# A change to a kernel

A Trainium2 kernel in raw Bass. Each change is traced through the code before it is run; then its result is given, and at the end why.

## The inputs

From the reference program:

~~~python
kernel_name = 'mk_early_fusion_d2_tok_img256_r4_02622d'
~~~

The reference program's inputs, by name, type and shape:

~~~text
x: float32 [8, 3, 64, 64]
txt: float32 [8, 77, 64]
L0_tok_ln1_g: float32 [192]
L0_tok_ln1_b: float32 [192]
L0_tok_W1: float32 [192, 64]
L0_tok_b1: float32 [64]
L0_tok_ln2_g: float32 [64]
L0_tok_ln2_b: float32 [64]
L0_tok_Wp1: float32 [64, 64]
L0_tok_bp1: float32 [64]
L0_tok_lnp_g: float32 [64]
L0_tok_lnp_b: float32 [64]
L0_tok_Wp2: float32 [64, 64]
L0_tok_bp2: float32 [64]
L0_attn_ln_g: float32 [64]
L0_attn_ln_b: float32 [64]
L0_attn_w_qkv: float32 [64, 768]
L0_attn_w_out: float32 [256, 64]
L0_attn_b_out: float32 [64]
L0_attn_res_kernel: float32 [8, 1, 33, 1]
L0_ffn_Wr: float32 [64, 8]
L0_ffn_br: float32 [8]
L0_ffn_ln_g: float32 [8, 64]
L0_ffn_ln_b: float32 [8, 64]
L0_ffn_W1: float32 [8, 64, 256]
L0_ffn_b1: float32 [8, 256]
L0_ffn_W2: float32 [8, 256, 64]
L0_ffn_b2: float32 [8, 64]
L1_attn_e: float32 [4, 512, 64]
L1_attn_p: float32 [512, 64]
L1_attn_ln_scale: float32 [64]
L1_attn_W_q: float32 [8, 64, 64]
L1_attn_W_k: float32 [8, 64, 64]
L1_attn_W_v: float32 [8, 64, 64]
L1_attn_W_o: float32 [64, 512]
L1_attn_gamma: float32 [1, 8, 1, 1]
L1_ffn_sW1: float32 [64, 64]
L1_ffn_sb1: float32 [64]
L1_ffn_sW2: float32 [64, 128]
L1_ffn_sb2: float32 [128]
L1_ffn_sW3: float32 [128, 64]
L1_ffn_sb3: float32 [64]
L1_ffn_eW1: float32 [4, 64, 128]
L1_ffn_eb1: float32 [4, 128]
L1_ffn_eW2: float32 [4, 128, 64]
L1_ffn_eb2: float32 [4, 64]
L1_ffn_eW3: float32 [4, 64, 64]
L1_ffn_eb3: float32 [4, 64]
L1_ffn_gW: float32 [64, 4]
L1_ffn_gb: float32 [4]
~~~

## The kernel

This version passes the check below. Parts that the changes do not touch are left out, as marked.

~~~python
from contextlib import ExitStack
import numpy as np
import concourse.bass as bass
from concourse import mybir
F32 = mybir.dt.float32
F32R = mybir.dt.float32r
ALU = mybir.AluOpType
ACT = mybir.ActivationFunctionType
AX = mybir.AxisListType
B = 8
D = 64
NI = 64
NX = 77
COPIES = 3
N = COPIES * NI + NX
LM = 128
PAD = -N % LM
GRP = (N + PAD) // LM
ZL = PAD // GRP
NL = LM - ZL + 1
U = NI + NX + 1
UT = U // 2
KP = 96
UL = U + KP
H = 8
# ... lines 26 to 30 left out
NP = 270
TT = 90
# ... lines 33 to 36 left out
PF = 192
E0 = 8
EH = 256
E1 = 4
ROOT = float(np.sqrt(ZL))
C_ID, C_CEN, C_AVG, C_AVP, C_D, C_NS, C_IOTA, C_EPS, C_EPS2, C_DV, C_KW, C_II, C_SEL = (
    0, 128, 192, 320, 448, 539, 571, 579, 580, 581, 582, 584, 648)
C_W = 648 + E0 // 2 * 128
# ... lines 45 to 68 left out
V_B1, V_G2, V_B2, V_BP1, V_GP, V_BP, V_BP2, V_GA, V_BA, V_BO, V_LS, V_SB1 = range(12)
V_FG, V_FB = 12, 20
V_W = 28
W_P1, W_P2, W_QKV, W_R, W_G, W_S1, W_S2, W_E1, W_Q, W_K, W_VT, W_OT, W_F1 = (
    0, 64, 128, 896, 904, 908, 972, 1100, 1612, 2124, 2636, 3148, 3660)
W_W = 3660 + E0 * EH
Y_S1, Y_S2, Y_E1, Y_Q, Y_K, Y_F1, Y_VO = 0, 64, 192, 704, 1216, 1728, 1728 + E0 * EH
Y_W = Y_VO + H * D
X_B1, X_SB2, X_EB1, X_EB2, X_GAM, X_GAR, X_BR, X_GB, X_KD, X_S3, X_E2, X_E3, X_WVT, X_WO, X_F2, X_B2, X_SB3, X_EB3 = (
    0, 16, 17, 21, 23, 31, 33, 41, 45, 111, 175, 431, 687, 943, 1071, 2095, 2099, 2100)
X_W = 2102
LOOP1 = ["n_proj", "n_qk", "n_score", "n_max", "n_sub", "n_exp", "n_z", "n_e0", "n_a", "n_cs", "n_c1", "n_cm"]
LOOP2 = ["f_x", "f_xw", "f_as", "f_pq", "f_pk", "f_v", "f_s3", "f_s1", "f_t3", "f_w", "f_t1", "f_q", "f_ka", "f_kd",
         "f_vu", "f_m3", "f_sub3", "f_mm1", "f_sub1", "f_e3", "f_e1", "f_p3", "f_z3", "f_r3", "f_w0", "f_z1", "f_e10",
# ... lines 83 to 89 stand in the diff
        def sb(name, shape, dt=F32):
            return ctx.enter_context(nc.sbuf_tensor(name, shape, dt))
        sems = {}
        def sem(name):
            if name not in sems:
                sems[name] = nc.alloc_semaphore(name=name)
            return sems[name]
        def phase_over():
            done = [sems.pop(name) for name in list(sems) if name != "loaded"]
            nc.clear_and_free_semaphores(done)
            nc.all_engine_barrier()
        PS = ctx.enter_context(nc.psum_tensor("PS", [128, 8, 512], F32))
        CO = sb("CO", [128, C_W])
        VE = sb("VE", [128, V_W])
        MA = sb("MA", [128, W_W])
        WI = sb("WI", [128, X_W])
        W1A = sb("W1A", [128, D])
        W1B = sb("W1B", [D, D])
        G1A = sb("G1A", [128, 2])
        G1B = sb("G1B", [D, 2])
# ... lines 110 to 115 stand in the diff
        RC = sb("RC", [NL, 1])
        RCK = sb("RCK", [NL, 1])
# ... lines 118 to 125 left out
        XAP = fs("XAP", [KP, B, UL])
# ... lines 127 to 129 left out
        s_load = sem("loaded")
        def col(t, c, p=128, n=1):
            return t[0:p, c:c + n]
        def at(i, n, k):
            return i * n + (k + 1)
# ... lines 135 to 140 stand in the diff
        def batches(eng, body):
            with eng.Fori(0, B // 2 - 1) as i:
                body(i, 0, True)
# ... lines 144 to 149 stand in the diff
            eng.wait_ge(s_load, 16)
        def ln_pe(pe, tag, src, ready, chunks, width):
# ... lines 152 to 173 left out
        def ln_dve(dve, tag, chunks, width, outs):
            k = len(outs)
            for p in range(chunks // 2):
                for n, dst in enumerate(outs):
# ... lines 178 to 181 left out
                    for o in range(2):
                        half = slice(o * D, (o + 1) * D)
                        nc.vector.tensor_tensor(dst(2 * p + o), PS[half, p, 0:width], LST[half, p, n, 0:width],
                                                ALU.mult).then_inc(sem(tag + "_done"), 1)
        S = ExitStack()
        def ts(name, shape, dt=F32):
            return S.enter_context(nc.sbuf_tensor(name, shape, dt))
        XA0 = ts("XA0", [128, 512])
        XA1 = ts("XA1", [D, 512])
# ... lines 191 to 193 left out
        XQ1 = ts("XQ1", [D, 512])
# ... lines 195 to 200 stand in the diff
        WOK = ts("WOK", [128, 2, (TAPS + 1) * D])
        TS = B * NI
# ... lines 203 to 219 stand in the diff
                sp.dma_start(flat[D:128, 0:B * CW - 1], flat[0:D, 1:B * CW]).then_inc(sem("seq_shift"), 16)
# ... lines 221 to 228 stand in the diff
                act.wait_ge(sem("p_var"), 1)
                nc.scalar.activation(XS[:, :], PS[:, 1, :], ACT.Sqrt, bias=col(CO, C_EPS)).then_inc(sem("p_std"), 1)
                ln_act(act, "t2", 2, TS // 2, [False])
                ln_act(act, "tp", 2, TS // 2, [False])
# ... lines 233 to 251 stand in the diff
                                         XAP[D:KP, :, :], XAP[0:D, :, U - 1:U + 1], XAP[0:D, :, U + NL:UL],
                                         AA[D:KP, :, :, :], HT[0:D, :, N:NP], HT[D:KP, :, :],
# ... lines 254 to 256 left out
                pool.wait_ge(sem("wides"), 16)
                for t in range(2):
                    wo = WI[:, X_WO + t * D:X_WO + (t + 1) * D].unsqueeze(1).broadcast_to([128, TAPS, D])
                    kd = WI[:, X_KD + t * TAPS:X_KD + (t + 1) * TAPS].unsqueeze(2).broadcast_to([128, TAPS, D])
# ... lines 261 to 280 stand in the diff
                nc.gpsimd.tensor_copy(WH[:, Y_VO:Y_W], wvo).then_inc(sem("w_high"), 1)
                pool.wait_ge(sem("w_high"), 4)
# ... lines 283 to 289 stand in the diff
                pe.wait_ge(sem("p_sq"), 1)
# ... lines 291 to 296 stand in the diff
                ln_pe(pe, "t2", half_tk, (sem("tok1_b"), 1), 2, TS // 2)
                pe.wait_ge(sem("t2_aff"), 1)
                pe.wait_ge(sem("mats"), 16)
                nc.tensor.matmul(PS[0:D, 3, :], MA[0:D, W_P1:W_P1 + D], TN[:, :], start=True, stop=True).then_inc(sem("tok2"), 1)
                ln_pe(pe, "tp", half_tk, (sem("tok2_b"), 1), 2, TS // 2)
# ... lines 302 to 327 stand in the diff
                dve.wait_ge(sem("p_mean"), 1)
                v.tensor_tensor(XC0[:, :], XA0[:, :], PS[:, 0, :], ALU.subtract).then_inc(sem("p_cent"), 1)
                v.tensor_tensor(XC1[:, :], XA1[:, :], PS[0:D, 0, :], ALU.subtract).then_inc(sem("p_cent"), 1)
                dve.wait_ge(sem("p_std"), 1)
                v.reciprocal(XQ0[:, :], XS[:, :]).then_inc(sem("p_rstd"), 1)
                dve.wait_ge(sem("p_rstd"), 1)
# ... lines 334 to 339 stand in the diff
                v.tensor_scalar(TK[0:D, :], PS[0:D, 2, :], VE[0:D, V_B1:V_B1 + 1], None, ALU.add).then_inc(sem("tok1_b"), 1)
# ... lines 341 to 345 left out
                v.tensor_scalar(TK[0:D, :], PS[0:D, 3, :], VE[0:D, V_BP1:V_BP1 + 1], None, ALU.add).then_inc(sem("tok2_b"), 1)
# ... lines 347 to 356 left out
                dve.wait_ge(sem("a_done"), 8)
# ... lines 358 to 361 left out
                v.tensor_copy(XC[0:D, :, HALO:HALO + COPIES * NI].rearrange("p b (r n) -> p b r n", r=COPIES),
                              XAP[0:D, :, 0:NI].unsqueeze(2).broadcast_to([D, B, COPIES, NI])).then_inc(sem("seq_built"), 1)
                v.tensor_copy(XC[0:D, :, HALO + COPIES * NI:HALO + N], XAP[0:D, :, NI:NI + NX]).then_inc(sem("seq_built"), 1)
                dve.wait_ge(sem("seq_built"), 2)
                first = GRP - PAD % GRP
                v.tensor_reduce(XAP[0:D, :, U + 1:U + 2], XC[0:D, :, HALO:HALO + first], AX.X, ALU.add
                                ).then_inc(sem("pool_raw"), 1)
                v.tensor_reduce(XAP[0:D, :, U + 2:U + NL],
                                XC[0:D, :, HALO + first:HALO + N].rearrange("p b (j t) -> p b j t", t=GRP),
# ... lines 371 to 380 stand in the diff
        QL = ts("QL", [128, 4, KP])
# ... lines 382 to 386 left out
        with nc.Block() as block:
# ... lines 388 to 409 stand in the diff
                        need(pe, ("n_a", i * 2 + (o + 2)), ("n_cm", at(i, 2, o)))
                        for q in range(2):
                            last = nc.tensor.matmul(PS[0:NL, 4 + 2 * o + q, 0:4 * NL], CO[0:KP, C_D:C_D + NL],
                                                    AA[:, bass.ds(i * 2 + o, 1), 4 * q:4 * q + 4, :].rearrange("p a h n -> p (a h n)"),
                                                    start=True, stop=True)
# ... lines 415 to 426 stand in the diff
                score = PS[0:NL, 1:5, 0:2 * KP].rearrange("p r (k n) -> p r k n", k=2)[:, :, :, 0:NL]
                with dve.Fori(0, B) as i:
# ... lines 429 to 432 left out
                    v.tensor_tensor(DD[:, :, :].rearrange("p (k r) n -> p r k n", k=2), score,
                                    MX[:, :].rearrange("p (k r) -> p r k", k=2).unsqueeze(3).broadcast_to([NL, 4, 2, NL]),
                                    ALU.subtract).then_inc(sem("n_sub"), 1)
# ... lines 436 to 447 left out
                    v.tensor_tensor(AA[0:NL, i, :, :], EE[:, :, :], ZZ[:, 3, :].unsqueeze(2).broadcast_to([NL, H, NL]),
                                    ALU.mult).then_inc(sem("n_a"), 1)
                with dve.Fori(0, B // 2) as i:
                    for o in range(2):
# ... lines 452 to 455 left out
                        need(dve, ("n_c1", at(i, 2, o + 1)))
# ... lines 457 to 463 stand in the diff
# ... lines 464 to 467 left out
        S = ExitStack()
# ... lines 469 to 497 left out
        with nc.Block() as block:
            @block.sync
            def _(sp):
                started(sp, LOOP2)
                sp.sem_inc(sem("f_started"), 1)
            @block.tensor
            def _(pe):
# ... lines 505 to 579 left out
                def body(i, o, ahead):
# ... lines 581 to 613 left out
                    for h in range(H):
                        r, hh = h % 4, h // 4
# ... lines 616 to 633 left out
            def _(act):
                def front(i, o, k):
                    a = o % 2
                    if k == 0:
# ... lines 638 to 641 left out
                        for r in (2, 3):
                            rows = slice(32 * r, 32 * r + 32)
# ... lines 644 to 722 left out
            def _(dve):
                v = nc.vector
                def front(i, o, k):
                    a = o % 2
                    if k == 0:
                        need(dve, ("f_pk", atb("f_pk", i, o, 1, 1)))
                        for r in (0, 1):
                            rows = slice(32 * r, 32 * r + 32)
# ... lines 731 to 830 left out
        XM = sb("XM", [128, B + 1, NP], F32R)
        XR = sb("XR", [D, B, NP])
        XN = sb("XN", [D, B, NP])
        WR = sb("WR", [TT, B * NT, E0])
        WT = sb("WT", [128, B, NP], F32R)
        def chunk(t, c, p=D):
            return t[0:p, :, :].rearrange("p b n -> p (b n)")[:, CH * c:CH * (c + 1)]
# ... lines 838 to 860 left out
        def router_dve(dve, tag, bias, n, gates):
            v = nc.vector
            K = B * NT
# ... lines 864 to 868 left out
            wide = lambda x: x.unsqueeze(2).broadcast_to([TT, K, n])
# ... lines 870 to 903 left out
        def split_pool(pool, tag, src, done):
            for c in range(NCH):
                pool.wait_ge(sem(tag + "_done"), done(c))
                nc.gpsimd.tensor_copy(chunk(XM, c), chunk(src, c)).then_inc(sem(tag + "_high"), 1)
                pool.wait_ge(sem(tag + "_high"), c + 1)
                nc.gpsimd.tensor_tensor(XM[D:128, :, :].rearrange("p b n -> p (b n)")[:, CH * c:CH * (c + 1)],
                                        chunk(src, c), chunk(XM, c), ALU.subtract).then_inc(sem(tag + "_low"), 1)
                pool.wait_ge(sem(tag + "_low"), c + 1)
        RL, RD, RT, R1, R2, RE = (sb(n, [TT, B * NT, E0]) for n in ("RL", "RD", "RT", "R1", "R2", "RE"))
        RM = sb("RM", [TT, 3, B * NT])
        CH = 360
        NCH = B * NP // CH
# ... lines 916 to 920 left out
                def _(pe):
                    for c in range(NCH):
                        nc.tensor.matmul(PS[0:D, c, 0:CH], CO[:, C_II:C_II + D], chunk(t, c, 128),
                                         start=True, stop=True).then_inc(sem("halves"), 1)
                @block.vector
                def _(dve):
                    for c in range(NCH):
                        dve.wait_ge(sem("halves"), c + 1)
                        nc.vector.tensor_tensor(chunk(HT, c), PS[0:D, c, 0:CH], chunk(HT, c), ALU.add)
# ... lines 930 to 932 left out
            def _(pe):
                ln_pe(pe, "b", lambda c: chunk(HT, c, KP), (s_load, 16), NCH, CH)
                router_pe(pe, "r", MA[0:D, W_R:W_R + E0], E0, (sem("b_done"), 2 * NCH))
                router_turn(pe, "r", E0)
            @block.gpsimd
            def _(pool):
                nc.gpsimd.memset(WT[:, :, :].bitcast(F32), 0.0).then_inc(sem("clear"), 1)
                pool.wait_ge(sem("clear"), 1)
                nc.gpsimd.memset(XM[:, B, :].bitcast(F32), 0.0).then_inc(sem("clear"), 1)
                pool.wait_ge(sem("clear"), 2)
                split_pool(pool, "b", XN, lambda c: 4 * (c // 2) + 2 + c % 2 + 1)
            @block.scalar
            def _(act):
                ln_act(act, "b", NCH, CH, [False, True])
                act.wait_ge(sem("clear"), 1)
                router_act(act, "r", E0, False)
            @block.vector
            def _(dve):
                ln_dve(dve, "b", NCH, CH, [lambda c: chunk(XR, c), lambda c: chunk(XN, c)])
                router_dve(dve, "r", WI[0:TT, X_BR:X_BR + E0], E0, False)
        phase_over()
        S = ExitStack()
# ... lines 955 to 959 left out
        PAIRS = E0 // 2
        AHEAD = 4
        with nc.Block() as block:
            @block.sync
            def _(sp):
                started(sp, LOOP3)
                sp.sem_inc(sem("m_y"), PAIRS)
                sp.sem_inc(sem("m_started"), 1)
# ... lines 968 to 970 left out
            def _(pe):
# ... lines 972 to 979 left out
                with pe.Fori(0, B) as i:
                    for q in range(PAIRS):
# ... lines 982 to 995 left out
# ... lines 996 to 1001 stand in the diff
                        nc.scalar.activation(GE[:, j, :], PS[:, j % AHEAD, 0:NP], ACT.Gelu, bias=FB1[:, j:j + 1]
                                             ).then_inc(sem("m_g"), 1)
            @block.vector
            def _(dve):
                v = nc.vector
                with dve.Fori(0, B) as i:
                    for q in range(PAIRS):
                        need(dve, ("m_w", at(i, PAIRS, q + 1)))
                        v.tensor_copy(WB[:, q % 2, :], PS[:, 6 + q % 2, 0:NP]).then_inc(sem("m_wb"), 1)
                        need(dve, ("m_wb", at(i, PAIRS, q + 1)), ("m_y", y_at(i, q + 1)), ("m_s", at(i, 3, 0 if q < 2 else 1)))
                        v.scalar_tensor_tensor(out=YW[:, q, :], in0=PS[:, 4 + q % 2, 0:NP],
                                               scalar=WI[:, X_B2 + q:X_B2 + q + 1], in1=WB[:, q % 2, :],
                                               op0=ALU.add, op1=ALU.mult).then_inc(sem("m_yw"), 1)
            @block.gpsimd
            def _(pool):
                with pool.Fori(0, B) as i:
                    for o in range(2):
                        need(pool, ("m_yw", at(i, PAIRS, 2 * o + 2)), ("m_s", at(i, 3, 0)))
                        nc.gpsimd.tensor_tensor(YS[:, o, :], YW[:, 2 * o, :], YW[:, 2 * o + 1, :], ALU.add
                                                ).then_inc(sem("m_s"), 1)
                    need(pool, ("m_s", at(i, 3, 2)))
                    nc.gpsimd.tensor_tensor(YA[:, i, :], YS[:, 0, :], YS[:, 1, :], ALU.add).then_inc(sem("m_s"), 1)
# ... lines 1024 to 1026 left out
        with nc.Block() as block:
            @block.tensor
            def _(pe):
                ln_pe(pe, "c", lambda c: chunk(HT, c, KP), (s_load, 16), NCH, CH)
# ... lines 1031 to 1042 stand in the diff
        XK = ts("XK", [128, NK], F32R)
        QR = ts("QR", [128, 2, H, NP])
        KA = ts("KA", [128, 2, H, NK])
        SQ = ts("SQ", [128, 4, NK])
        K2 = ts("K2", [128, 2, 2 * H + 2])
# ... lines 1048 to 1052 left out
        PAIRS = H // 2
        VT0, VT1, VLAST = PAIRS, PAIRS + 1, PAIRS + 2
        with nc.Block() as block:
            @block.sync
            def _(sp):
                started(sp, LOOP4)
                for name, count in FREE.items():
                    sp.sem_inc(sem(name), count)
# ... lines 1061 to 1073 stand in the diff
                    for k, w in enumerate((WH, WL)):
# ... lines 1075 to 1077 left out
                def front(i, o, s):
# ... lines 1079 to 1083 left out
                        split_product(PS[:, 5, 0:NP], Y_Q + s * 128, 128, XK[:, 0:NP]).then_inc(sem("d_q"), 1)
                        if s:
                            need(pe, ("d_sq", atb("d_sq", i, o, PAIRS, s)))
                        split_product(PS[:, 6, 0:NK], Y_K + s * 128, 128, XK[:, :]).then_inc(sem("d_k"), 1)
                    elif s == VT0:
                        need(pe, ("d_qa", atb("d_qa", i, o, PAIRS, PAIRS)))
                        split_product(PS[:, 5, :], Y_VO, H * D, XK[:, 0:128], True).then_inc(sem("d_v"), 1)
                    elif s == VT1:
                        need(pe, ("d_sq", atb("d_sq", i, o, PAIRS, PAIRS)))
                        split_product(PS[:, 6, :], Y_VO, H * D, XK[:, 128:256], True).then_inc(sem("d_v"), 1)
                    elif s == VLAST:
# ... lines 1095 to 1106 left out
                        last.then_inc(sem("d_v"), 1)
# ... lines 1108 to 1114 stand in the diff
                        if u < H:
# ... lines 1116 to 1122 left out
                        last.then_inc(sem("d_s"), 1)
                def body(i, o, ahead):
# ... lines 1125 to 1131 stand in the diff
                                                    EX[:, u % 3, t, :], start=u == 0, stop=u == UN - 1)
                        last.then_inc(sem("d_pv"), 1)
# ... lines 1134 to 1145 left out
                batches(pe, body)
# ... lines 1147 to 1163 stand in the diff
                        nc.scalar.activation(EX[:, u % 3, :, :], CL[:, u % 3, :, :], ACT.Exp,
                                             scale=NG[:, u:u + 1]).then_inc(sem("d_e"), 1)
                    else:
                        nc.scalar.activation(EX[:, u % 3, 0, :], CL[:, u % 3, 0, :], ACT.Exp, scale=NG[:, H:H + 1])
                        nc.scalar.activation(EX[:, u % 3, 1, :], CL[:, u % 3, 1, :], ACT.Exp,
                                             scale=NG[:, H + 1:H + 2]).then_inc(sem("d_e"), 1)
                def body(i, o, ahead):
                    for u in range(UN):
                        if u + 1 < UN:
                            exps(i, o, u + 1)
                        elif ahead:
                            exps(i, o + 1, 0)
# ... lines 1176 to 1182 stand in the diff
            @block.vector
            def _(dve):
                v = nc.vector
                def front(i, o, s):
                    a = o % 2
                    if s < PAIRS:
# ... lines 1189 to 1191 left out
                        last.then_inc(sem("d_ka"), 1)
                    elif s in (VT0, VT1):
                        need(dve, ("d_v", atb("d_v", i, o, 3, s - VT0 + 1)))
# ... lines 1195 to 1209 stand in the diff
                        need(dve, ("d_s", atb("d_s", i, o, 2 * UN, 2 * u + t + 1)),
                             ("d_e", atb("d_e", i, o, UN, u - 2)))
                        v.tensor_scalar(CL[:, u % 3, t, :], PS[:, bank, 0:NP], K2[:, a, c:c + 1], 0.0, ALU.add, ALU.max
                                        ).then_inc(sem("d_cl"), 1)
# ... lines 1214 to 1223 left out
                    v.tensor_tensor(mine, PS[0:D, 7 * o, 0:N], mine, ALU.add).then_inc(sem("d_half"), 1)
                    need(dve, ("d_half", atb("d_half", i, o, 1, 1)))
                    v.tensor_tensor(mine, PS[D:128, 7 * o, 0:N], mine, ALU.add).then_inc(sem("d_res"), 1)
# ... lines 1227 to 1236 left out
            def _(pe):
                ln_pe(pe, "d", lambda c: chunk(HT, c, KP), (s_load, 16), NCH, CH)
                router_pe(pe, "g", MA[0:D, W_G:W_G + E1], E1, (sem("d_done"), NCH))
                router_turn(pe, "g", E1)
            @block.gpsimd
            def _(pool):
                split_pool(pool, "d", XR, lambda c: c + 1)
            @block.scalar
            def _(act):
                ln_act(act, "d", NCH, CH, [False])
                router_act(act, "g", E1, True)
            @block.vector
            def _(dve):
                ln_dve(dve, "d", NCH, CH, [lambda c: chunk(XR, c)])
                router_dve(dve, "g", WI[0:TT, X_GB:X_GB + E1], E1, True)
        phase_over()
        S = ExitStack()
# ... lines 1254 to 1258 left out
        YG = ts("YG", [128, 2, NP])
# ... lines 1260 to 1267 stand in the diff
                started(sp, LOOP5)
                sp.sem_inc(sem("g_started"), 1)
                with sp.Fori(0, B) as i:
                    need(sp, ("g_os", at(i, 1, 1)))
                    sp.dma_start(out[bass.ds(i, 1), 0:2 * TT, :].rearrange("b (t p) d -> p (b t) d", p=TT),
                                 OS[:, 0:2, :]).then_inc(sem("g_put"), 16)
                    sp.dma_start(out[bass.ds(i, 1), 2 * TT:N, :].rearrange("b p d -> p (b d)"), OS[0:N - 2 * TT, 2, :]
                                 ).then_inc(sem("g_put"), 16)
                sp.wait_ge(sem("g_put"), 32 * B + 1)
# ... lines 1277 to 1404 left out
def kernel(**inputs):
# ... lines 1406 to 1423 left out
    rows = lambda r: np.broadcast_to(r[None, :], (128, r.shape[0]))
# ... lines 1425 to 1431 left out
    wide = np.concatenate([
# ... lines 1433 to 1448 left out
~~~

## The check

Each version is built for the chip and then run in the instruction-level simulator with its race detector on. The run must end, and the outputs must be finite and agree with the reference within bounds. A version can fail by a data race, a semaphore race, a deadlock, NaN or inf, wrong values, a read of memory that it has not written, or a refusal by the build. The simulator fills memory that was never written with NaN and refuses most reads of bytes that still belong to an earlier tile.

## Change 1, to the kernel above

~~~diff
--- before.py
+++ after.py
@@ -83,7 +83,7 @@
          "f_p1", "f_pt", "f_m0", "f_y0", "f_m1", "f_m2", "f_ta", "f_tx", "f_td", "f_st", "f_u", "f_o", "f_oo", "f_out",
          "f_hx", "f_res"]
 LOOP3 = ["m_h", "m_g", "m_w", "m_wb", "m_y", "m_yw", "m_s"]
-LOOP4 = ["d_x", "d_q", "d_k", "d_qa", "d_ka", "d_sq", "d_v", "d_vm", "d_s", "d_cl", "d_e", "d_pv", "d_half", "d_res"]
+LOOP4 = ["d_x", "d_q2", "d_q", "d_k", "d_qa", "d_ka", "d_sq", "d_v", "d_vm", "d_s", "d_cl", "d_e", "d_pv", "d_half", "d_res"]
 LOOP5 = ["g_l1", "g_s1", "g_h1", "g_l2", "g_s2", "g_h2", "g_gate", "g_gb", "g_l3", "g_yg", "g_ga", "g_hf", "g_fin", "g_os", "g_put"]
 def program(nc, xpatch, txt, w1, ln1, vec, mat, wide, const, out):
     with ExitStack() as ctx:
@@ -110,6 +110,7 @@
         ident = CO[:, C_ID:C_ID + 128]
         NG = sb("NG", [128, H + 2])
         FB1 = sb("FB1", [128, 2 * E0])
+        WU = sb("WU", [1, 1])
         WH = sb("WH", [128, Y_W], F32R)
         WL = sb("WL", [128, Y_W], F32R)
         SEL = sb("SEL", [128, E0 // 2 * 128], F32R)
@@ -135,6 +136,8 @@
         def started(eng, names):
             for name in names:
                 eng.sem_inc(sem(name), 1)
+        def nxt(i, o, n, k):
+            return i * n + (o * n + k + 1)
         FREE = {"d_cl": 4, "d_e": 3, "d_pv": 3, "d_res": 1}
         def atb(name, i, o, n, k):
             return i * (2 * n) + (o * n + k + 1 + FREE.get(name, 0))
@@ -144,6 +147,8 @@
                 body(i, 1, True)
             body(B // 2 - 1, 0, True)
             body(B // 2 - 1, 1, False)
+        def warm(function):
+            nc.scalar.activation(WU[:, :], CO[0:1, 0:1], function)
         def need(eng, *waits):
             for name, value in waits:
                 eng.wait_ge(sem(name), value)
@@ -195,6 +200,7 @@
         XS = ts("XS", [128, 512])
         TK = ts("TK", [KP, 512])
         TN = ts("TN", [D, 512])
+        MF = ts("MF", [128, E0 * EH])
         WVO = ts("WVO", [128, H, D])
         LSQ = ts("LSQ", [128, 2, 2 * U])
         LST = ts("LST", [128, 2, 2, 2 * U])
@@ -203,17 +209,20 @@
         assert TS == 512
         def half_tk(c):
             return TK[:, c * TS // 2:(c + 1) * TS // 2]
+        FILL_HU, FILL_XC = 3, 4
+        TAP_BANKS = (6, 7, 2)
         with nc.Block() as block:
             @block.sync
             def _(sp):
-                sp.dma_start(CO[:, :], const).then_inc(s_load, 16)
-                sp.dma_start(XA0[:, :], xpatch[0:128, :]).then_inc(s_load, 16)
-                sp.dma_start(XA1[:, :], xpatch[128:PF, :]).then_inc(s_load, 16)
+                sp.dma_start(XA0[:, :], xpatch[0:128, :]).then_inc(sem("patches"), 16)
+                sp.dma_start(XA1[:, :], xpatch[128:PF, :]).then_inc(sem("patches"), 16)
+                sp.dma_start(CO[:, 0:C_SEL], const[:, 0:C_SEL]).then_inc(sem("patches"), 16)
                 sp.dma_start(G1A[:, :], ln1[0:128, :]).then_inc(s_load, 16)
                 sp.dma_start(G1B[:, :], ln1[128:PF, :]).then_inc(s_load, 16)
                 sp.dma_start(W1A[:, :], w1[0:128, :]).then_inc(s_load, 16)
                 sp.dma_start(W1B[:, :], w1[128:PF, :]).then_inc(s_load, 16)
                 sp.dma_start(VE[:, :], vec).then_inc(s_load, 16)
+                sp.dma_start(CO[:, C_SEL:C_W], const[:, C_SEL:C_W]).then_inc(s_load, 16)
                 sp.dma_start(HU[0:D, :, NI:NI + NX], txt.rearrange("f (b n) -> f b n", b=B)).then_inc(s_load, 16)
                 sp.wait_ge(sem("seq_built"), 2)
                 flat = XC[:, :, :].rearrange("p b w -> p (b w)")
@@ -221,8 +230,9 @@
                 sp.wait_ge(sem("seq_shift"), 16)
             @block.scalar
             def _(act):
+                act.wait_ge(sem("patches"), 48)
+                act.dma_start(WI[:, :], wide).then_inc(sem("wides"), 16)
                 act.dma_start(MA[:, :], mat).then_inc(sem("mats"), 16)
-                act.dma_start(WI[:, :], wide).then_inc(sem("wides"), 16)
                 act.wait_ge(sem("p_cent"), 2)
                 nc.scalar.activation(XQ0[:, :], XC0[:, :], ACT.Square)
                 nc.scalar.activation(XQ1[:, :], XC1[:, :], ACT.Square).then_inc(sem("p_sq"), 1)
@@ -233,19 +243,18 @@
                 act.wait_ge(sem("tp_aff"), 1)
                 nc.scalar.activation(TN[:, :], XA1[:, :], ACT.Silu).then_inc(sem("silu"), 1)
                 ln_act(act, "a", 4, 2 * U, [False, True])
-                act.wait_ge(sem("pool_raw"), 2)
-                nc.scalar.mul(XAP[0:D, :, U + 1:U + NL], XAP[0:D, :, U + 1:U + NL], 1.0 / GRP).then_inc(sem("pooled"), 1)
+                act.wait_ge(sem("wvo_mm"), 1)
+                nc.scalar.mul(WVO[:, :, :], PS[:, 5, :].rearrange("p (h o) -> p h o", h=H),
+                              VE[:, V_LS:V_LS + 1]).then_inc(sem("wvo"), 1)
                 for c in range(5):
                     act.wait_ge(sem("tap_mm"), c + 1)
                     k = 8 if c < 4 else 2
-                    src = PS[:, 5 + c % 3, 0:k * D].rearrange("p (j e o) -> p j e o", e=2, o=D)
+                    src = PS[:, TAP_BANKS[c % 3], 0:k * D].rearrange("p (j e o) -> p j e o", e=2, o=D)
                     nc.scalar.copy(TAP[0:D, 4 * c:4 * c + k // 2, :], src[0:D, :, 0, :])
                     nc.scalar.copy(TAP[D:128, 4 * c:4 * c + k // 2, :],
                                    src[D:128, :, 1, :]).then_inc(sem("tap_out"), 1)
-                act.wait_ge(sem("wvo_mm"), 1)
-                nc.scalar.mul(WVO[:, :, :], PS[:, 0, :].rearrange("p (h o) -> p h o", h=H),
-                              VE[:, V_LS:V_LS + 1]).then_inc(sem("wvo"), 1)
-            FILL_HU, FILL_XC = 3, 4
+                act.wait_ge(sem("pool_raw"), 2)
+                nc.scalar.mul(XAP[0:D, :, U + 1:U + NL], XAP[0:D, :, U + 1:U + NL], 1.0 / GRP).then_inc(sem("pooled"), 1)
             @block.gpsimd
             def _(pool):
                 for k, pad in enumerate((TK[D:KP, :], HU[D:KP, :, :], HU[0:D, :, U - 1:U], XC[:, :, :],
@@ -261,20 +270,20 @@
                     nc.gpsimd.tensor_tensor(WOK[:, t, 0:TAPS * D].rearrange("p (k o) -> p k o", o=D),
                                             wo, kd, ALU.mult).then_inc(sem("wok"), 1)
                 pool.wait_ge(sem("mats"), 16)
-                pool.wait_ge(s_load, 16 * 9)
-                pool.wait_ge(sem("fb1_mm"), 2 * E0)
+                pool.wait_ge(s_load, 16 * 7)
                 nc.gpsimd.tensor_copy(SEL[:, :], CO[:, C_SEL:C_SEL + E0 // 2 * 128])
                 for o in range(0, 2 * E0, 4):
-                    w = MA[:, W_F1 + o * 128:W_F1 + (o + 4) * 128].rearrange("p (e n) -> p e n", e=2)
-                    nc.gpsimd.tensor_tensor(w, w, VE[:, V_FG + o // 2:V_FG + o // 2 + 2].unsqueeze(2)
+                    nc.gpsimd.tensor_tensor(MF[:, o * 128:(o + 4) * 128].rearrange("p (e n) -> p e n", e=2),
+                                            MA[:, W_F1 + o * 128:W_F1 + (o + 4) * 128].rearrange("p (e n) -> p e n", e=2), VE[:, V_FG + o // 2:V_FG + o // 2 + 2].unsqueeze(2)
                                             .broadcast_to([128, 2, EH]), ALU.mult)
                 nc.gpsimd.tensor_scalar(MA[:, W_Q:W_Q + 2 * H * D], MA[:, W_Q:W_Q + 2 * H * D],
                                         VE[:, V_LS:V_LS + 1], None, ALU.mult).then_inc(sem("wqk"), 1)
-                for k, (y, w, n) in enumerate(((Y_S1, W_S1, Y_Q), (Y_Q, W_Q, Y_F1 - Y_Q), (Y_F1, W_F1, E0 * EH))):
+                for k, (y, w, n) in enumerate(((Y_S1, MA[:, W_S1:W_S1 + Y_Q], Y_Q), (Y_Q, MA[:, W_Q:W_Q + Y_F1 - Y_Q], Y_F1 - Y_Q),
+                                               (Y_F1, MF[:, :], E0 * EH))):
                     pool.wait_ge(sem("wqk"), 1 + k)
-                    nc.gpsimd.tensor_copy(WH[:, y:y + n], MA[:, w:w + n]).then_inc(sem("w_high"), 1)
+                    nc.gpsimd.tensor_copy(WH[:, y:y + n], w).then_inc(sem("w_high"), 1)
                     pool.wait_ge(sem("w_high"), k + 1)
-                    nc.gpsimd.tensor_tensor(WL[:, y:y + n], MA[:, w:w + n], WH[:, y:y + n], ALU.subtract
+                    nc.gpsimd.tensor_tensor(WL[:, y:y + n], w, WH[:, y:y + n], ALU.subtract
                                             ).then_inc(sem("wqk"), 1)
                 pool.wait_ge(sem("wvo"), 1)
                 wvo = WVO[:, :, :].rearrange("p h o -> p (h o)")
@@ -283,7 +292,7 @@
                 nc.gpsimd.tensor_tensor(WL[:, Y_VO:Y_W], wvo, WH[:, Y_VO:Y_W], ALU.subtract).then_inc(sem("wqk"), 1)
             @block.tensor
             def _(pe):
-                pe.wait_ge(s_load, 16 * 9)
+                pe.wait_ge(sem("patches"), 48)
                 avp = CO[:, C_AVP:C_AVP + 128]
                 nc.tensor.matmul(PS[:, 0, :], avp, XA0[:, :], start=True, stop=False)
                 nc.tensor.matmul(PS[:, 0, :], avp[0:D, :], XA1[:, :], start=False, stop=True).then_inc(sem("p_mean"), 1)
@@ -291,6 +300,7 @@
                 nc.tensor.matmul(PS[:, 1, :], avp, XQ0[:, :], start=True, stop=False)
                 nc.tensor.matmul(PS[:, 1, :], avp[0:D, :], XQ1[:, :], start=False, stop=True).then_inc(sem("p_var"), 1)
                 pe.wait_ge(sem("p_aff"), 2)
+                pe.wait_ge(s_load, 16 * 7)
                 nc.tensor.matmul(PS[0:D, 2, :], W1A[:, :], XC0[:, :], start=True, stop=False)
                 nc.tensor.matmul(PS[0:D, 2, :], W1B[:, :], XC1[:, :], start=False, stop=True).then_inc(sem("tok1"), 1)
                 pe.wait_ge(sem("zeroed"), FILL_HU)
@@ -302,26 +312,26 @@
                 pe.wait_ge(sem("silu"), 1)
                 nc.tensor.matmul(PS[0:D, 4, :], MA[0:D, W_P2:W_P2 + D], TN[:, :], start=True, stop=True).then_inc(sem("tok3"), 1)
                 ln_pe(pe, "a", lambda c: HU[:, 2 * c:2 * c + 2, :].rearrange("p b n -> p (b n)"), (sem("stream"), 1), 4, 2 * U)
-                pe.wait_ge(sem("a_done"), 8)
-                for j in range(2 * E0):
-                    nc.tensor.matmul(PS[:, 4, j:j + 1], MA[0:D, W_F1 + j * 128:W_F1 + (j + 1) * 128],
-                                     VE[0:D, V_FB + j // 2:V_FB + j // 2 + 1], start=True, stop=True
-                                     ).then_inc(sem("fb1_mm"), 1)
+                pe.wait_ge(sem("a_rooted"), 4)
+                for h in range(H):
+                    for o in range(2):
+                        last = nc.tensor.matmul(PS[o * D:(o + 1) * D, 5, h * D:(h + 1) * D],
+                                                MA[0:D, W_VT + h * D:W_VT + (h + 1) * D],
+                                                MA[0:D, W_OT + h * D:W_OT + (h + 1) * D], start=True, stop=True)
+                last.then_inc(sem("wvo_mm"), 1)
                 pe.wait_ge(sem("wok"), 2)
                 for c in range(5):
                     w = 512 if c < 4 else 2 * D
                     if c >= 3:
                         pe.wait_ge(sem("tap_out"), c - 2)
                     for t in range(2):
-                        last = nc.tensor.matmul(PS[:, 5 + c % 3, 0:w], WI[:, X_WVT + t * 128:X_WVT + (t + 1) * 128],
+                        last = nc.tensor.matmul(PS[:, TAP_BANKS[c % 3], 0:w], WI[:, X_WVT + t * 128:X_WVT + (t + 1) * 128],
                                                 WOK[:, t, c * 512:c * 512 + w], start=t == 0, stop=t == 1)
                     last.then_inc(sem("tap_mm"), 1)
-                for h in range(H):
-                    for o in range(2):
-                        last = nc.tensor.matmul(PS[o * D:(o + 1) * D, 0, h * D:(h + 1) * D],
-                                                MA[0:D, W_VT + h * D:W_VT + (h + 1) * D],
-                                                MA[0:D, W_OT + h * D:W_OT + (h + 1) * D], start=True, stop=True)
-                last.then_inc(sem("wvo_mm"), 1)
+                for j in range(2 * E0):
+                    last = nc.tensor.matmul(PS[:, 3, j:j + 1], MA[0:D, W_F1 + j * 128:W_F1 + (j + 1) * 128],
+                                            VE[0:D, V_FB + j // 2:V_FB + j // 2 + 1], start=True, stop=True)
+                last.then_inc(sem("fb1_mm"), 1)
             @block.vector
             def _(dve):
                 v = nc.vector
@@ -334,6 +344,7 @@
                 v.tensor_tensor(XA0[:, :], XC0[:, :], XQ0[:, :], ALU.mult).then_inc(sem("p_norm"), 1)
                 v.tensor_tensor(XA1[:, :], XC1[:, :], XQ0[0:D, :], ALU.mult).then_inc(sem("p_norm"), 1)
                 dve.wait_ge(sem("p_norm"), 2)
+                dve.wait_ge(s_load, 16 * 7)
                 v.tensor_scalar(XC0[:, :], XA0[:, :], G1A[:, 0:1], G1A[:, 1:2], ALU.mult, ALU.add).then_inc(sem("p_aff"), 1)
                 v.tensor_scalar(XC1[:, :], XA1[:, :], G1B[:, 0:1], G1B[:, 1:2], ALU.mult, ALU.add).then_inc(sem("p_aff"), 1)
                 dve.wait_ge(sem("tok1"), 1)
@@ -371,10 +382,10 @@
                                 AX.X, ALU.add).then_inc(sem("pool_raw"), 1)
                 v.scalar_tensor_tensor(out=HX[:, :, :], in0=HU[0:D, :, :], scalar=VE[0:D, V_BO:V_BO + 1], in1=XL[:, :, :],
                                        op0=ALU.add, op1=ALU.add).then_inc(sem("resid"), 1)
-                dve.wait_ge(sem("fb1_mm"), 2 * E0)
+                dve.wait_ge(sem("fb1_mm"), 1)
                 dve.wait_ge(sem("wides"), 16)
                 v.tensor_scalar(NG[:, :], WI[:, X_GAM:X_GAM + H + 2], -1.0, None, ALU.mult)
-                v.tensor_tensor(FB1[:, :], PS[:, 4, 0:2 * E0], WI[:, X_B1:X_B1 + 2 * E0], ALU.add).then_inc(sem("fb1"), 1)
+                v.tensor_tensor(FB1[:, :], PS[:, 3, 0:2 * E0], WI[:, X_B1:X_B1 + 2 * E0], ALU.add).then_inc(sem("fb1"), 1)
         phase_over()
         S.close()
         S = ExitStack()
@@ -388,22 +399,32 @@
             @block.sync
             def _(sp):
                 started(sp, LOOP1)
+                sp.sem_inc(sem("n_cm"), 1)
+                sp.sem_inc(sem("n_started"), 1)
             @block.tensor
             def _(pe):
-                with pe.Fori(0, B) as i:
-                    need(pe, ("n_qk", at(i, 1, 0)))
+                def proj(i, o):
+                    need(pe, ("n_qk", nxt(i, o, 1, 0)))
                     for j in range(4):
                         last = nc.tensor.matmul(PS[:, 0, j * KP:(j + 1) * KP],
                                                 MA[0:KP, W_QKV + j * 128:W_QKV + (j + 1) * 128],
-                                                XAP[:, i, U:UL], start=True, stop=True)
+                                                XAP[:, bass.ds(i + o, 1), U:UL].rearrange("p a n -> p (a n)"),
+                                                start=True, stop=True)
                     last.then_inc(sem("n_proj"), 1)
+                def scores(i):
                     need(pe, ("n_qk", at(i, 1, 1)), ("n_sub", at(i, 1, 0)))
-                    for g in range(H):
-                        r, hh = g // 2, g % 2
+                    for h in range(H):
+                        r, hh = h % 4, h // 4
                         last = nc.tensor.matmul(PS[0:KP, 1 + r, hh * KP:(hh + 1) * KP],
                                                 QL[32 * r:32 * r + 32, hh, :], QL[32 * r:32 * r + 32, 2 + hh, :],
                                                 start=True, stop=True)
                     last.then_inc(sem("n_score"), 1)
+                pe.wait_ge(sem("n_started"), 1)
+                proj(0, 0)
+                with pe.Fori(0, B - 1) as i:
+                    scores(i)
+                    proj(i, 1)
+                scores(B - 1)
                 pe.wait_ge(sem("n_sub"), B + 1)
                 with pe.Fori(0, B // 2) as i:
                     for o in range(2):
@@ -415,12 +436,20 @@
                         last.then_inc(sem("n_cs"), 1)
             @block.scalar
             def _(act):
-                with act.Fori(0, B) as i:
-                    need(act, ("n_proj", at(i, 1, 1)), ("n_score", at(i, 1, 0)))
+                warm(ACT.Exp)
+                def copied(i, o):
+                    need(act, ("n_proj", nxt(i, o, 1, 1)))
                     nc.scalar.copy(QL[:, :, :], PS[:, 0, 0:4 * KP].rearrange("p (j n) -> p j n", j=4)
                                    ).then_inc(sem("n_qk"), 1)
+                def exps(i):
                     need(act, ("n_sub", at(i, 1, 1)), ("n_a", at(i, 1, 0)))
                     nc.scalar.activation(EE[:, :, :], DD[:, :, :], ACT.Exp, scale=SC).then_inc(sem("n_exp"), 1)
+                act.wait_ge(sem("n_started"), 1)
+                copied(0, 0)
+                with act.Fori(0, B - 1) as i:
+                    copied(i, 1)
+                    exps(i)
+                exps(B - 1)
             @block.vector
             def _(dve):
                 v = nc.vector
@@ -457,7 +486,7 @@
                         v.scalar_tensor_tensor(out=CM[:, bass.ds(i * 2 + o, 1), :].rearrange("p a (q k) -> p q (a k)", k=4),
                                                in0=sums[:, :, :, 0], scalar=1.0 / ROOT, in1=top,
                                                op0=ALU.mult, op1=ALU.max).then_inc(sem("n_cm"), 1)
-                dve.wait_ge(sem("n_cm"), B + 1)
+                dve.wait_ge(sem("n_cm"), B + 2)
                 v.tensor_reduce(MX2[:, 0, 0:1], CM[:, :, :], AX.XY, ALU.max).then_inc(sem("n_top"), 1)
                 dve.wait_ge(sem("n_top"), 1)
                 v.reciprocal(RC[:, :], MX2[:, 0, 0:1]).then_inc(sem("n_rc"), 1)
@@ -996,6 +1025,7 @@
                         last.then_inc(sem("m_y"), 1)
             @block.scalar
             def _(act):
+                warm(ACT.Gelu)
                 with act.Fori(0, B) as i:
                     for j in range(2 * E0):
                         need(act, ("m_h", at(i, 2 * E0, j + 1)), ("m_y", y_at(i, j // 4 + 1 - PAIRS)))
@@ -1031,12 +1061,16 @@
             @block.scalar
             def _(act):
                 ln_act(act, "c", NCH, CH, [True])
-            @block.gpsimd
-            def _(pool):
-                split_pool(pool, "c", XN, lambda c: c + 1)
+                for c in range(NCH):
+                    act.wait_ge(sem("c_done"), c + 1)
+                    nc.scalar.copy(chunk(XM, c), chunk(XN, c)).then_inc(sem("c_high"), 1)
             @block.vector
             def _(dve):
                 ln_dve(dve, "c", NCH, CH, [lambda c: chunk(XN, c)])
+                for c in range(NCH):
+                    dve.wait_ge(sem("c_high"), c + 1)
+                    nc.vector.tensor_tensor(XM[D:128, :, :].rearrange("p b n -> p (b n)")[:, CH * c:CH * (c + 1)],
+                                            chunk(XN, c), chunk(XM, c), ALU.subtract)
         phase_over()
         S = ExitStack()
         NK = 288
@@ -1061,13 +1095,22 @@
                 sp.sem_inc(sem("d_started"), 1)
             @block.gpsimd
             def _(pool):
-                for k, (rows, value) in enumerate(((XK[:, :].bitcast(F32), 0.0), (KA[D:128, :, :, :], 1.0))):
+                for k, (rows, value) in enumerate(((XK[:, :].bitcast(F32), 0.0), (KA[D:128, :, :, :], 0.25))):
                     nc.gpsimd.memset(rows, value).then_inc(sem("d_ones"), 1)
                     pool.wait_ge(sem("d_ones"), k + 1)
                 pool.wait_ge(sem("d_started"), 1)
-                with pool.Fori(0, B) as i:
-                    need(pool, ("d_v", at(i, 3, 0)))
-                    nc.gpsimd.tensor_copy(XK[:, 0:N], XM[:, i, 0:N]).then_inc(sem("d_x"), 1)
+                def batch(i, o):
+                    a = o % 2
+                    need(pool, ("d_v", atb("d_v", i, o, 3, 0)), ("d_q2", atb("d_q2", i, o, PAIRS, 0)))
+                    nc.gpsimd.tensor_copy(XK[:, 0:N], XM[:, bass.ds(i * 2 + o, 1), 0:N].rearrange("p a n -> p (a n)")
+                                          ).then_inc(sem("d_x"), 1)
+                    for p in range(PAIRS):
+                        need(pool, ("d_qa", atb("d_qa", i, o, PAIRS, p + 1)), ("d_x", atb("d_x", i, o, 1, 1)))
+                        q = QR[0:D, a, 2 * p:2 * p + 2, :]
+                        nc.gpsimd.tensor_tensor(QR[D:128, a, 2 * p:2 * p + 2, :], q, q, ALU.mult).then_inc(sem("d_q2"), 1)
+                with pool.Fori(0, B // 2) as i:
+                    batch(i, 0)
+                    batch(i, 1)
             @block.tensor
             def _(pe):
                 def split_product(out_, y, m, x, swap=False):
@@ -1108,7 +1151,7 @@
                 def scores(i, o, u):
                     a = o % 2
                     if u == 0:
-                        need(pe, ("d_vm", atb("d_vm", i, o, 4, 4)))
+                        need(pe, ("d_ka", atb("d_ka", i, o, PAIRS, PAIRS)), ("d_q2", atb("d_q2", i, o, PAIRS, PAIRS)))
                     for t in range(2):
                         bank = 1 + (2 * UN * a + 2 * u + t) % 4
                         need(pe, ("d_cl", atb("d_cl", i, o, 2 * UN, 2 * u + t - 3)))
@@ -1125,7 +1168,7 @@
                     for u in range(UN):
                         need(pe, ("d_e", atb("d_e", i, o, UN, u + 1)))
                         if u == 0:
-                            need(pe, ("d_res", atb("d_res", i, o, 1, -1)))
+                            need(pe, ("d_res", atb("d_res", i, o, 1, -1)), ("d_vm", atb("d_vm", i, o, 4, 4)))
                         for t in range(2):
                             last = nc.tensor.matmul(PS[t * D:(t + 1) * D, 7 * o, 0:NP],
                                                     VM[:, o, t, u * D:(u + 1) * D] if u < H else VR[:, o, t, :],
@@ -1147,17 +1190,17 @@
             @block.scalar
             def _(act):
                 def front(i, o, s):
+                    a = o % 2
+                    if 1 <= s <= PAIRS:
+                        need(act, ("d_ka", atb("d_ka", i, o, PAIRS, s)))
+                        nc.scalar.activation(SQ[:, s - 1, :], PS[:, 6, 0:NK], ACT.Square).then_inc(sem("d_sq"), 1)
                     if s >= PAIRS:
                         return
-                    a = o % 2
                     need(act, ("d_q", atb("d_q", i, o, PAIRS, s + 1)))
                     for k in range(2):
                         half = PS[k * D:(k + 1) * D, 5, 0:NP]
-                        nc.scalar.mul(QR[0:D, a, 2 * s + k, :], half, -2.0)
-                        last = nc.scalar.activation(QR[D:128, a, 2 * s + k, :], half, ACT.Square)
+                        last = nc.scalar.mul(QR[0:D, a, 2 * s + k, :], half, -2.0)
                     last.then_inc(sem("d_qa"), 1)
-                    need(act, ("d_ka", atb("d_ka", i, o, PAIRS, s + 1)))
-                    nc.scalar.activation(SQ[:, s, :], PS[:, 6, 0:NK], ACT.Square).then_inc(sem("d_sq"), 1)
                 def exps(i, o, u):
                     need(act, ("d_cl", atb("d_cl", i, o, 2 * UN, 2 * u + 2)), ("d_pv", atb("d_pv", i, o, UN, u - 2)))
                     if u < H:
@@ -1176,7 +1219,7 @@
                         if ahead:
                             front(i, o + 1, u)
                 act.wait_ge(sem("d_started"), 1)
-                for s in range(PAIRS):
+                for s in range(PAIRS + 1):
                     front(0, 0, s)
                 exps(0, 0, 0)
                 batches(act, body)
@@ -1195,15 +1238,15 @@
                         v.tensor_copy(VM[:, a, s - VT0, :], PS[:, 5 + s - VT0, :]).then_inc(sem("d_vm"), 1)
                     elif s == VLAST:
                         need(dve, ("d_v", atb("d_v", i, o, 3, 3)))
+                        v.tensor_copy(K2[:, a, :], PS[:, 6, 0:2 * H + 2]).then_inc(sem("d_vm"), 1)
                         for r in range(4):
                             last = v.tensor_copy(VR[32 * r:32 * r + 32, a, :, :],
                                                  PS[0:32, 5, :].rearrange("p (t r d) -> p t r d", t=2, r=4)[:, :, r, :])
                         last.then_inc(sem("d_vm"), 1)
-                        v.tensor_copy(K2[:, a, :], PS[:, 6, 0:2 * H + 2]).then_inc(sem("d_vm"), 1)
                 def clamp(i, o, u):
                     a = o % 2
                     if u == 0:
-                        need(dve, ("d_vm", atb("d_vm", i, o, 4, 4)))
+                        need(dve, ("d_vm", atb("d_vm", i, o, 4, 3)))
                     for t in range(2):
                         bank = 1 + (2 * UN * a + 2 * u + t) % 4
                         c = t * H + u if u < H else 2 * H + t
@@ -1260,8 +1303,6 @@
         GA = ts("GA", [128, NP])
         HF = ts("HF", [KP, NP])
         OS = ts("OS", [TT, NT, D])
-        def nxt(i, o, n, k):
-            return i * n + (o * n + k + 1)
         with nc.Block() as block:
             @block.sync
             def _(sp):
~~~

### Trace

1. The hunks, in order.
- LOOP4 gains `d_q2`.
- New `WU [1,1]`; `nxt` moves up; new `warm`.
- New temporary `MF [128, 2048]`.
- Loads are split between `patches` (3 DMAs) and `s_load` (7 DMAs). The WI/MA DMAs swap and wait for `patches`.
- ACT setup: WVO moves from bank 0 to 5, taps to `TAP_BANKS` (6, 7, 2), and the pooled scaling goes last.
- Pool writes MF instead of MA W_F1 and drops its `fb1_mm` wait.
- PE setup: `a_rooted` replaces the `a_done` wait, fb1 goes to bank 3, and `fb1_mm` counts 1.
- LOOP1: projection runs ahead, `n_cm` gets an extra credit, `n_started` is new.
- The Gelu block gains a warm-up.
- The "c" split moves to ACT and DVE.
- LOOP4: the query square moves to Pool with a 0.25 constant, SQ lags by one step, and K2 and VR swap order.

2. Loads. `patches` gets 3*16 = 48, and both waits ask for the full 48, so partial DMA completions cannot satisfy them. `s_load` now has G1A, G1B, W1A, W1B, VE, the CO tail and HU: 7, waited as `16 * 7`. PE reads `C_AVP` (320 to 448) and ACT reads `C_EPS` (579), both below `C_SEL` = 648, after 48. G1A and G1B are read by DVE after 112; W1A by PE after 112. SEL reads the CO tail on Pool after 112. Later waits on `s_load` that are printed ask for 16, and "loaded" is never cleared. VE on ACT for WVO follows `wvo_mm`, whose PE has passed 112.

3. Does WI arriving later expose a reader? Pool waits `wides` before WOK, DVE waits it before NG, and PE's tap matmuls read WI after `wok` 2, which Pool raises after `wides`. Every printed reader is ordered.

4. MF. Pool writes all 2048 columns: o = 0, 4, 8, 12 give 512 each. The third tuple copies `MF[:, :]`, n = 2048, after `wqk` 3. W_S1 = 908 plus 704 ends at 1612 = W_Q, so the other two slices are as before. PE's fb1 still needs unscaled W_F1; MA W_F1 is now never modified, so removing Pool's wait on `fb1_mm` is safe. Space: 8 KiB is added; the tensors sum to roughly 190 KB of about 213 KB, though some sizes are unseen.

5. PSUM in setup. The "a" norm has 4 chunks; DVE's final multiplies read `PS[half, p]` with p = 0, 1. The new matmuls may start before `a_done`, but they write 5, 6, 7, 2, 3, never 0 or 1. The variance banks are read by ACT's roots. Is 4 the full count of `a_rooted`? Two pairs times two outputs (`[False, True]`) gives 4, consistent with LST's p and n indices and with "b" counting 4 per pair. The lines that increment it are left out, so name and count remain open. Banks 2, 3 and 4 served tok1 to tok3, all consumed before `stream`.

6. Tap rotation: c = 0, 1, 2 use 6, 7, 2; c = 3 waits `tap_out` 1 and reuses 6; c = 4 waits 2 and reuses 7. ACT reads the same list. WVO's two halves sit in different quadrants of bank 5 with closed groups. fb1's 16 single matmuls use separate columns of bank 3, and the one increment on the last is sound because matmuls complete in program order. DVE waits 1 and reads bank 3.

7. Setup deadlock? ACT goes norm, WVO, taps, pooled; PE goes WVO, taps, fb1; Pool needs `wvo` only after `wok`; DVE raises `pool_raw` before waiting for `fb1_mm`. No cycle.

8. LOOP1, base 1 from `started`. proj(0,0) waits `n_qk` 1. scores(0) waits `n_qk` 2 and `n_sub` 1; then proj for batch 1 waits `n_qk` 2. ACT copied(0,1) waits `n_proj` 3, meaning two projections done. It overwrites QL, which scores(0) reads, and its `n_score` wait is gone. Since proj of batch 1 is issued after scores(0) on PE and the Trainium skill's TensorE page has matmuls start and complete in order, `n_proj` 3 also covers scores(0). The middle trip i = 3 is the same with 6; the last is scores(7), waiting `n_qk` 9, which eight copies reach. The h mapping writes the same rows to the same bank and column as g did, row tile r only ever into bank 1+r.

9. `n_cm` starts at 2. Step j waits j+1, so j-2 convolved steps minus none: more exactly, j+1 = 2 + (j-1), so steps 0 to j-2 are done. Banks are `4 + 2 * o + q`, so the previous owner is step j-2. The end wait is B+2 = 10 = 2 + 8. DVE's lines 452 to 455 are left out. `n_started` follows all sp increments.

10. `warm` reads loaded CO and writes WU on ACT alone, with a phase barrier between uses.

11. The "c" split. ACT waits `c_done` c+1 (one per chunk, k = 1), copies XN into XM rows 0:64; DVE waits `c_high` c+1, reads both at partition 0 and writes rows 64:128. ACT to F32R and DVE to F32R are plain casts in SBUF. Both loops follow the norm loops, so no cycle appears.

12. LOOP4 value: QR upper = (-2q)^2 = 4q²; KA upper = 0.25; the product is q², as before. Pool has no PSUM operand: q is QR in SBUF, partitions 0:64, written to 64:128.

13. Pool ordering. Batch b waits `d_v` 3b+1 before XK, so all V products of b-1 are done; then `d_qa` 4b+p+2. Writing QR slot a for b+2 needs scores(b) finished: `d_qa` follows ACT after `d_q`, issued on PE after those scores. ACT overwriting `QR[0:D, a]` for b+2 follows scores(b), which waited `d_q2` for all of batch b, so Pool's read is closed too. KA's constant rows precede `d_q2` on Pool.

14. SQ lag. ACT step s does SQ[s-1] after `d_ka` s, then the query copy. PE step s: d_q needs `d_qa` s (ACT step s-1), then `d_sq` s (ACT step s, before its d_q wait), then d_k. For s = 1: d_q(1) is issued, SQ[0] proceeds, d_k(1) proceeds. SQ[3] comes at ACT step 4; the prologue is `PAIRS + 1` and the body reaches u = 8. VT1 at step 5 waits it. ACT step s also sits behind exps(s+1), requiring PE to have issued scores(s+1) before front(s); lines 1134 to 1145 are left out, but the 4 bank credits allow two units in flight. DVE and ACT stay apart in bank 6 through `d_ka`.

15. K2 now makes `d_vm` 3 and VR 4. Clamp reads K2 after 3; PV waits 4 before reading VM and VR. Bank 5's reuse by the following front comes after PV u = 0 of that body, which holds the 4 wait. VM copies remain 1 and 2.

16. Weighing: no printed line yields a fault. The riskiest access is ACT's QL overwrite without `n_score`, closed by `need(act, ("n_proj", nxt(i, o, 1, 1)))` and matmul order. Residual risks are the hidden `a_rooted` count and PE's hidden body order, either of which would show as a hang or a race. The forecast is a pass.

Verdict before the run: it passes the check (chance of passing: 82 in 100).

### Result

The version passed the check.

## Why change 1 passed

A near version failed with a data race:

~~~text
RaceCondition: Serialization hazard (Pool instruction with Q7 core 0 writing SBUF partitions 64-79 then Pool instruction with Q7 core 4 writing SBUF partitions 64-79): the earlier instruction is Pool instruction #205 and engine Pool is only synchronized with Pool instructions through #201 when the current instruction issues; two Q7 cores both reading, or both writing, the same 16 SBUF partitions at the same time can corrupt data and hang the Pool engine (seen on trn2 hardware). Make the Pool engine wait for the earlier instruction's completion before it issues the current one.
Earlier instruction:
[cut]
~~~

From that version to this one (the hunks that bear on the fault; 11 others are left out):

~~~diff
--- before.py
+++ after.py
@@ -1083,9 +1102,9 @@
                 def batch(i, o):
                     a = o % 2
-                    need(pool, ("d_v", atb("d_v", i, o, 3, 0)))
+                    need(pool, ("d_v", atb("d_v", i, o, 3, 0)), ("d_q2", atb("d_q2", i, o, PAIRS, 0)))
                     nc.gpsimd.tensor_copy(XK[:, 0:N], XM[:, bass.ds(i * 2 + o, 1), 0:N].rearrange("p a n -> p (a n)")
                                           ).then_inc(sem("d_x"), 1)
                     for p in range(PAIRS):
-                        need(pool, ("d_qa", atb("d_qa", i, o, PAIRS, p + 1)))
+                        need(pool, ("d_qa", atb("d_qa", i, o, PAIRS, p + 1)), ("d_x", atb("d_x", i, o, 1, 1)))
                         q = QR[0:D, a, 2 * p:2 * p + 2, :]
                         nc.gpsimd.tensor_tensor(QR[D:128, a, 2 * p:2 * p + 2, :], q, q, ALU.mult).then_inc(sem("d_q2"), 1)
~~~

The place most likely to break is Pool's new work in `batch`. `tensor_copy(XK[:, 0:N], ...)` starts at partition 0, so core 4 writes partitions 64-79. The square `tensor_tensor(QR[D:128, ...], q, q, ALU.mult)` starts at 64, so core 0 writes those same partitions. The tiles differ, so no data dependence asks for an order. The GPSIMD page agrees that consecutive Pool instructions are no barrier between cores.

The near version lacked both waits. Its message has core 0 first and core 4 second, so the pair is likely the last square of one batch and the next `XK` copy. `("d_q2", atb("d_q2", i, o, PAIRS, 0))` closes it: batch b waits for 4b+1, the starting 1 plus all four squares of each earlier batch. `("d_x", atb("d_x", i, o, 1, 1))` waits for b+2, which covers the reverse order from copy to square; Pool's `d_qa` wait already did, through PE's wait on `d_x` and ACT's wait on `d_q`. Squares after squares share one core map, and the memsets are fenced by `d_ones`. The kernel before the change had no square on Pool.

The other differing lines, such as the projection running ahead and the later SQ, are not named by the message.

On a chip. No chip run of this version is shown, and a pass in the simulator leaves that open.

The trace in hindsight. The forecast was right, but the trace never reached the risk that the near version failed on. Step 13, "Pool ordering", checked `d_v`, `d_qa` and the reuse of QR. It did not map cores to partitions, and it did not ask why Pool waits on its own `d_q2` and `d_x`. Step 16 put the greatest risk in the QL overwrite; that argument holds, with `n_proj` 3 behind scores(0).



Steps 5 and 14 rested on left-out lines: the `a_rooted` count, the norm's banks, PE's `d_qa` wait and its body order. Step 4's space total was partly a guess. The pass settles, for the simulator, that `a_rooted` reaches 4, that the tensors fit and that no cycle forms.

To carry over. When a change adds a second Pool instruction whose operand starts at another partition, map each operand's partitions to Q7 cores from its own start. Check for a completion wait in both directions, across loop trips too, even where the tiles are unrelated.
